# A change to a kernel

A Trainium2 kernel in raw Bass. Each change is traced through the code before it is run; then its result is given, and at the end why.

## The inputs

From the reference program:

~~~python
kernel_name = 'mk_sandwich_d1_jaxref_r8_9dc564'
~~~

The reference program's inputs, by name, type and shape:

~~~text
L0_attn_x: float32 [8, 256, 128]
L0_attn_W_qkv: float32 [128, 384]
L0_attn_b_qkv: float32 [384]
L0_attn_W_out: float32 [128, 128]
L0_attn_b_out: float32 [128]
L0_attn_rel_bias: float32 [257, 16]
L0_ffn_w1_w: float32 [512, 128]
L0_ffn_w1_s: float32 [512]
L0_ffn_w2_w: float32 [512, 128]
L0_ffn_w2_s: float32 [512]
L0_ffn_h1_w: float32 [512, 512]
L0_ffn_h1_s: float32 [512]
L0_ffn_h2_w: float32 [512, 512]
L0_ffn_h2_s: float32 [512]
L0_ffn_w3_w: float32 [128, 512]
L0_ffn_w3_s: float32 [128]
~~~

## The kernel

This version passes the check below. Parts that the changes do not touch are left out, as marked.

~~~python
import concourse.bass as bass
from concourse import mybir
from contextlib import ExitStack
F32 = mybir.dt.float32
F32R = mybir.dt.float32r
I32 = mybir.dt.int32
AX = mybir.AxisListType
ALU = mybir.AluOpType
ACT = mybir.ActivationFunctionType
B, S, D = 8, 256, 128
H, DK = 16, 8
HID = 512
# ... lines 13 to 21 left out
CH = 512
NCH = TOK // CH
TPC = CH // P
BPC = CH // S
NK = HID // P
PAIRS = H // 2
GROUPS = H // 4
# ... lines 29 to 33 left out
RANGES = 2
RPAIRS = PAIRS // RANGES
# ... lines 36 to 41 left out
UNITS = ((0, 2), (2, 2), (4, 4), (8, 4), (12, 4))
# ... lines 43 to 45 left out
BY_PE = (7,)
BY_DVE = (2, 5)
LAST_BY_DVE = (1, 2, 4, 5, 6)
LOW_AT_SLOT = {2 * s + k: 2 * i + k for i, s in enumerate(BY_PE) for k in range(2)}
# ... lines 50 to 60 left out
def build(nc, x, wq, wk, wv, bqk, brows, bv, wo, bo, ext, w1, s1, w2, s2, h1, h1s, h2, h2s, w3, w3s,
          ident_in, out):
    ctx = ExitStack()
    with ctx:
        def sb(name, shape, dt=F32):
            return ctx.enter_context(nc.sbuf_tensor(name, shape, dt))
        def sem(name):
            return ctx.enter_context(nc.semaphore(name))
        ident = sb("ident", [P, P])
        identr = sb("identr", [P, P], F32R)
        wq_sb = sb("wq_sb", [P, D])
        wk_sb = sb("wk_sb", [P, D])
        wv_sb = sb("wv_sb", [P, D])
        wo_sb = sb("wo_sb", [P, D])
        bq_sb = sb("bq_sb", [P, 2])
# ... lines 76 to 84 left out
        mhalf = sb("mhalf", [P, TPC])
        table_loaded = sb("table_loaded", [P, 1])
# ... lines 87 to 103 left out
        rows_at = lo_at + 2 * len(BY_PE) * WIN
        room = sb("room", [P, max(rows_at + 4 * PAIRS * S, 2 * NK * CH * SLOTS)], F32R)
        table_hi = room[:, hi_at:lo_at].rearrange("p (h c) -> p h c", h=H)
        table_lo = room[:, lo_at:rows_at].rearrange("p (h c) -> p h c", h=2 * len(BY_PE))
# ... lines 108 to 112 left out
        mx = sb("mx", [P, RANGES, TPB, 2, RPAIRS])
        mrow = sb("mrow", [2 * RPAIRS, RANGES, S], F32R)
        zeros = sb("zeros", [2 * PAIRS, S], F32R)
        ones = sb("ones", [2 * PAIRS, S], F32R)
        blank = sb("blank", [P, P], F32R)
# ... lines 118 to 120 left out
        oT = sb("oT", [P, 2, GROUPS, S])
# ... lines 122 to 132 left out
        gate = raw[:, :, :].rearrange("p h c -> p (h c)")[:, 0:2 * CH].rearrange("p (a n) -> p a n", a=2)
# ... lines 134 to 137 left out
        pv = ctx.enter_context(nc.psum_tensor("pv", [P, 512], F32))
        misc = ctx.enter_context(nc.psum_tensor("misc", [P, 512], F32))
        bank = [place[0][:, 0, :], place[0][:, 1, :], place[1][:, 0, :], place[1][:, 1, :],
                place[2][:, 0, :], place[2][:, 1, :], pv[:, :], misc[:, :]]
        TBANK, QBANK, KBANK, VBANK = (7, 7, 6, 7, 7), (None, 5, 6, 7, 7), (None, 4, 7, 7, 7), (6, 6, 6, 7, 7)
        T_AT, V_AT = (0, S, 0, 0, 0), (0, S, 0, 0, 0)
        GBANK = ((0, 1), (2, 3))
        A1_BANK = ((4, 5, 6, 0), (1, 2, 3, 4), (6, 4, 5, 0), (1, 2, 3, 6))
        A2_BANK = ((5, 6, 0, 1), (2, 3, 4, 5), (4, 5, 0, 1), (2, 3, 6, 4))
        Y3_BANK, BACK_BANK = (5, 0), (1, 2)
        def max_tile(i):
            return place[1 + i % 2 if i < PAIRS else i % 3]
        def score_tile(i):
            return place[i % 3]
        SHARED = PAIRS - 2
        q_dram = nc.dram_tensor("q_parts", (2, P, TOK), F32, kind="Internal").ap()
# ... lines 154 to 160 stand in the diff
        raw_in = [sem(f"raw_in{s}") for s in range(PAIRS)]
        scales_in = sem("scales_in")
        ffn_w_in = [sem(f"ffn_w_in{i}") for i in range(5)]
        const_set = sem("const_set")
        blank_set = sem("blank_set")
        bq_scaled = sem("bq_scaled")
        identr_set = sem("identr_set")
        ones_set = sem("ones_set")
        extra_in = sem("extra_in")
# ... lines 170 to 173 left out
        row_zeros = sem("row_zeros")
        row_w_set = [sem(f"row_w_set{i}") for i in range(2)]
# ... lines 176 to 186 left out
        xT_set = sem("xT_set")
# ... lines 188 to 195 left out
        rows_in = [[sem(f"rows_in{r}{p}") for p in range(2)] for r in range(RANGES)]
        mrow_in = [sem(f"mrow_in{r}") for r in range(RANGES)]
# ... lines 198 to 200 left out
        mrow_set = sem("mrow_set")
# ... lines 202 to 205 left out
        pv_ready = sem("pv_ready")
        oT_set = sem("oT_set")
# ... lines 208 to 253 left out
            return ffn_parts[:, slot, 0, k, :], ffn_parts[:, slot, 1, k, :]
        LAST = NCH - 1
        ZERO_DMAS = 2
        MROW_DMAS = 2
        PARTS_OUT = 4 * 16
        SECOND_DMAS = 8
        ROW_DMAS = 8
        POST_MOMENTS = 2 * NU
        scale = float(1.0 / DK ** 0.5)
# ... lines 263 to 269 stand in the diff
            return BY_DVE if b + 1 < B else LAST_BY_DVE
        def by_act(b):
            return tuple(s for s in range(PAIRS) if s not in BY_PE + by_dve(b))
        def biases_by(by, b, s):
            return sum(len(by(n)) for n in range(b)) + sum(i <= s for i in by(b))
        def wait_max_place(eng, i):
            if 2 <= i < PAIRS:
                eng.wait_ge(ms_read, i - 1)
            elif i == PAIRS:
                eng.wait_ge(ms_read, PAIRS)
            elif i > PAIRS:
                eng.wait_ge(exp_done, i - PAIRS)
        def wait_score_place(eng, i):
            if i == 0:
                eng.wait_ge(rows_set, 2 * PAIRS)
            elif i == 1:
                eng.wait_ge(ms_read, PAIRS - 1)
            elif i + SHARED < B * PAIRS:
# ... lines 288 to 296 stand in the diff
                copy(to, src).then_inc(row_w_set[i], 1)
        def load_table(eng, s):
            eng.dma_start(raw[:, 2 * s:2 * s + 2, :],
                          bass.AP(tensor=ext.tensor, offset=2 * s * EXT,
                                  ap=[[1, P], [EXT, 2], [1, WIN]])).then_inc(raw_in[s], 16)
        def send_mrow(eng, b, r):
            eng.wait_ge(mrow_set, b * RANGES + r + 1)
            for half in range(2):
                to = 64 * half + KROWS
                eng.dma_start(q_rows[to:to + 1, b % 2, r * RPAIRS:(r + 1) * RPAIRS, :].bitcast(F32),
                              mrow[half * RPAIRS:(half + 1) * RPAIRS, r, :].bitcast(F32)).then_inc(mrow_in[r], 16)
        @block.sync
        def _(sp):
            xv = x.rearrange("(t p) d -> p t d", p=P)
            def load_x(u):
                first, tiles = UNITS[u]
                sp.dma_start(xs[:, first:first + tiles, :], xv[:, first:first + tiles, :]).then_inc(x_in[u], 16)
            load_x(0)
            sp.dma_start(ident[:, :], ident_in).then_inc(ident_loaded, 16)
            load_x(1)
            load_table(sp, 0)
            load_x(2)
            load_table(sp, 1)
            load_table(sp, 2)
            sp.wait_ge(ones_set, 2)
            for half in range(2):
                to = 64 * half + KROWS
                for rows, src in ((q_rows, zeros), (k_rows, ones)):
                    sp.dma_start(rows[to:to + 1, 1, :, :].bitcast(F32), src[0:PAIRS, :].bitcast(F32)).then_inc(extra_in, 16)
# ... lines 326 to 332 stand in the diff
                sp.dma_start(bass.AP(tensor=dram.tensor, offset=dram.offset + first * plane,
                                     ap=[[row, P], [step * plane, 2], [1, src.shape[-1]]]),
                             bass.AP(tensor=src.tensor, offset=src.offset,
                                     ap=[[at, P], [0, 2], [1, src.shape[-1]]])).then_inc(done, 16)
            def store_parts(u):
                first, tiles = UNITS[u]
                tok = slice(first * P, (first + tiles) * P)
                for i, dram in enumerate((q_dram, k_dram)):
                    sp.wait_ge(qk_hi_set, (u - 1) * 2 + i + 1)
                    hi = qk_hi[u][:, i, :].bitcast(F32)
                    if i == 0:
                        sp.dma_start(dram[0, :, tok], hi).then_inc(parts_out[u], 16)
                    else:
                        store_twice(dram[:, :, tok], 0, 2, hi, parts_out[u])
                    sp.wait_ge(qk_lo_set, (u - 1) * 2 + i + 1)
                    sp.dma_start(dram[1, :, tok], qk_lo[u][:, i, :].bitcast(F32)).then_inc(parts_out[u], 16)
            def row_dmas(b, first, pairs, done):
                for half in range(2):
                    for rows, dram, second in ((q_rows, q_dram, 0), (k_rows, k_dram, 1)):
                        for n in range(2):
                            to = 64 * half + n * 2 * DK
                            src = bass.AP(tensor=dram.tensor,
                                          offset=n * second * P * TOK + (half * HALF + first) * TOK + b * S,
                                          ap=[[H * TOK, 2 * DK], [TOK, pairs], [1, S]])
                            sp.dma_start(rows[to:to + 2 * DK, b % 2, first:first + pairs, :].bitcast(F32),
                                         src).then_inc(done, 16)
            def load_rows(b, r):
                if b % BPC == 0 and r == 0:
                    sp.wait_ge(parts_out[UNIT_OF[b]], PARTS_OUT)
                for half in range(2):
                    to = 64 * half + KROWS
                    sp.dma_start(q_rows[to:to + 1, b % 2, r * RPAIRS:(r + 1) * RPAIRS, :].bitcast(F32),
# ... lines 365 to 380 stand in the diff
                        sp.dma_start(dst, src).then_inc(scales_in, 16)
                if 1 <= b <= len(matrices):
                    at, src = matrices[b - 1]
                    sp.dma_start(w_lo[:, at:at + src.shape[-1]], src).then_inc(ffn_w_in[b - 1], 16)
                if b + 2 < B:
                    sp.wait_ge(st_ready, b * PAIRS + RPAIRS)
                    load_rows(b + 2, 0)
                if b == 0:
                    for dst, src in ((wo_sb[:, :], wo), (bo_bc[:, :], bo.broadcast_to((P, D)))):
                        sp.dma_start(dst, src).then_inc(out_w_in, 16)
                    store_parts(3)
                if b + 1 < B:
                    send_mrow(sp, b + 1, 0)
                if b == 3:
                    store_parts(4)
                if b + 2 < B:
                    sp.wait_ge(st_ready, b * PAIRS + PAIRS)
                    load_rows(b + 2, 1)
            ov = out.rearrange("(t p) d -> p t d", p=P)
            for c in range(NCH + 1):
                first, tiles = (c * TPC, TPC) if c < LAST else (LAST * TPC + (c - LAST) * TPB, TPB)
                sp.wait_ge(out_set, c + 1)
                sp.dma_start(ov[:, first:first + tiles, :], xs[:, first:first + tiles, :]).then_inc(out_done, 16)
            sp.wait_ge(out_done, (NCH + 1) * 16)
        @block.gpsimd
        def _(pool):
            nc.gpsimd.memset(mhalf[:, :], -0.5).then_inc(const_set, 1)
            nc.gpsimd.memset(zeros[:, :].bitcast(F32), 0.0).then_inc(ones_set, 1)
            nc.gpsimd.memset(ones[:, :].bitcast(F32), 1.0).then_inc(ones_set, 1)
            nc.gpsimd.memset(row_w, 0.0).then_inc(row_zeros, 1)
            nc.gpsimd.memset(vx[:, :, :, DK:VC], 1.0).then_inc(const_set, 1)
            pool.wait_ge(const_set, 2)
            def inv_std(n, width, at=0):
                pool.wait_ge(var_set, n)
                nc.gpsimd.tensor_tensor(rstd[:, at:at + width], mv[:, at:at + width, 1], mhalf[:, 0:width],
                                        ALU.pow).then_inc(rstd_set, 1)
            def x_inv_std(u):
                inv_std(u + 1, UNITS[u][1], UNITS[u][0])
            def table_high(s):
                pool.wait_ge(raw_in[s], 16)
# ... lines 421 to 439 stand in the diff
                if piece * WPIECE < 4 * CH:
                    pool.wait_ge(parts_out[3], PARTS_OUT)
                elif piece * WPIECE < 8 * CH:
                    pool.wait_ge(parts_out[4], PARTS_OUT)
                if piece == 0:
                    pool.wait_ge(xnT_ready, NU)
                    nc.gpsimd.memset(w_low_all_0, 1.0).then_inc(w_low_all_0_set, 1)
                if piece + 1 == WPIECES:
# ... lines 448 to 461 left out
                nc.gpsimd.tensor_tensor(w_low_all_0, w_low_all_0, is_0 if last else is_0.bitcast(F32),
                                        ALU.mult).then_inc(w_low_all_0_set, 1)
            for b in range(B):
# ... lines 465 to 467 left out
                for piece in SPLIT_AT[b]:
# ... lines 469 to 488 left out
        def _(dve):
            nc.vector.memset(blank[:, :].bitcast(F32), 0.0).then_inc(blank_set, 1)
            def moments(src, tiles, base, at=0):
                for t in range(tiles):
                    last = nc.vector.bn_stats(stats[:, t, :], src(t))
# ... lines 494 to 501 left out
            def normalize(dst, src, t, at=0):
                return nc.vector.tensor_scalar(dst, src, mv[:, at + t, 0:1], rstd[:, at + t:at + t + 1],
                                               ALU.subtract, ALU.mult)
            def x_moments(u):
                first, tiles = UNITS[u]
                dve.wait_ge(x_in[u], 16)
                moments(lambda t: xs[:, first + t, :], tiles, u * 2, first)
            def x_normalize(u):
                first, tiles = UNITS[u]
                dve.wait_ge(rstd_set, u + 1)
                if u >= 3:
                    dve.wait_ge(xnT_ready, 2 if u == 3 else 4)
                for t in range(tiles):
                    last = normalize(x_norm[u][:, t, :], xs[:, first + t, :], t, first)
                last.then_inc(xn_set, 1)
            def q_and_k_low(u, i):
                dve.wait_ge(qk_hi_set, (u - 1) * 2 + (i + 1))
                src = bank[(QBANK, KBANK)[i][u]][:, 0:UNITS[u][1] * P].rearrange("p (b n) -> p b n", n=S)
                nc.vector.scalar_tensor_tensor(
                    out=qk_lo[u][:, i, :].rearrange("p (b n) -> p b n", n=S),
                    in0=reverse_rows(src) if i == 0 else src, scalar=bq_sb[:, i:i + 1],
                    in1=qk_hi[u][:, i, :].bitcast(F32).rearrange("p (b n) -> p b n", n=S),
                    op0=ALU.add, op1=ALU.subtract).then_inc(qk_lo_set, 1)
            def keep_v(u):
                first, tiles = UNITS[u]
                dve.wait_ge(v_ready, u + 1)
                if u == 0:
                    dve.wait_ge(const_set, 2)
                    dve.wait_ge(bv_in, 16)
                nc.vector.tensor_tensor(
                    vx[:, first:first + tiles, :, 0:DK],
                    bank[VBANK[u]][:, V_AT[u]:V_AT[u] + tiles * P].rearrange("p (t h d) -> p t h d", t=tiles, h=H),
# ... lines 534 to 546 stand in the diff
            dve.wait_ge(brows_scaled, 1)
# ... lines 548 to 562 stand in the diff
                    mx[:, s // RPAIRS, :, :, s % RPAIRS].rearrange("p i k -> p k i"),
                    max_tile(b * PAIRS + s)[:, :, :].rearrange("p k (i n) -> p k i n", i=TPB),
                    AX.X, ALU.max, negate=True).then_inc(ms_read, 1)
            def write_bias(i):
                wait_score_place(dve, i)
                nc.vector.tensor_copy(score_tile(i)[:, :, :].rearrange("p k (j n) -> p k j n", j=2),
                                      pair_windows(raw[:, :, :], i % PAIRS)).then_inc(bias_set_dve, 1)
            base = POST_MOMENTS
            def weigh(b, it):
# ... lines 572 to 576 left out
                nc.vector.tensor_tensor(
                    on[:, it, :].rearrange("p (h d) -> p h d", h=H), heads[:, :, 0:DK],
                    rsum[:, :].rearrange("p (h o) -> p h o", o=1).broadcast_to((P, H, DK)),
                    ALU.mult).then_inc(on_set, 1)
# ... lines 581 to 602 left out
                    dve.wait_ge(zT_ready, b)
                for t in range(TPB):
                    last = normalize(z[:, t, :], xs[:, b * TPB + t, :], t)
                last.then_inc(z_set, 1)
            def z_low(b):
                dve.wait_ge(z_hi_set, b + 1)
                tok = slice(b * S, (b + 1) * S)
                nc.vector.tensor_tensor(z_parts[:, 1, tok], misc[:, 0:S], z_parts[:, 0, tok].bitcast(F32),
                                        ALU.subtract).then_inc(z_lo_set, 1)
# ... lines 612 to 625 stand in the diff
                dve.wait_ge(w_low_top_set, 1)
                nc.vector.tensor_scalar(w_low_top[:, :], w_low_top[:, :], 0.0, None,
                                        ALU.is_equal).then_inc(w_low_top_set, 1)
            def any_low():
                dve.wait_ge(w_low_row, 1)
                nc.vector.tensor_reduce(w_low_any[:, :], misc[0:1, 0:P], AX.X, ALU.max).then_inc(w_low_any_set, 1)
            for b in range(B):
                for s in range(PAIRS):
                    if b + 1 < B:
# ... lines 635 to 641 left out
                    if b == 0:
                        if s in (2, 3):
                            q_and_k_low(3, s - 2)
                        if s == 4:
                            keep_v(3)
                        if s == 6:
                            x_moments(4)
                        if s == 7:
                            x_normalize(4)
                    if b > 0:
# ... lines 652 to 661 left out
                        if s == 6:
                            second_norm(b - 1)
                            if b in (2, 3):
                                q_and_k_low(4, b - 2)
# ... lines 666 to 678 left out
            def gate_product(c, k):
# ... lines 680 to 684 left out
                nc.vector.scalar_tensor_tensor(
                    out=act_f[:, G_HALF[c], k, :], in0=bank[GBANK[k % 2][1]], scalar=hs[:, 1, k:k + 1],
                    in1=gate[:, k % 2, :], op0=ALU.mult, op1=ALU.mult).then_inc(gate_set, 1)
# ... lines 688 to 760 left out
            last_moments(1)
            last_norm(1)
            layer_low(3, 1, (0, 1, 2))
            last_moments(2)
            layer_low(3, 1, (3,))
            last_norm(2)
            for half in range(2):
                end_moments(half)
            for half in range(2):
# ... lines 770 to 777 stand in the diff
            act.wait_ge(const_set, 1)
            nc.scalar.activation(table_loaded[:, :], mhalf[:, 0:1], ACT.Exp)
            def keep_xT(u):
                act.wait_ge(xnT_ready, u + 1)
                if u == 4:
                    act.wait_ge(v_ready, 4)
                nc.scalar.copy(xT_of[u], bank[TBANK[u]][:, T_AT[u]:T_AT[u] + UNITS[u][1] * P]).then_inc(xT_set, 1)
            def q_and_k_high(u, i):
                act.wait_ge((q_ready, k_ready)[i], u)
                src = bank[(QBANK, KBANK)[i][u]][:, 0:UNITS[u][1] * P].rearrange("p (b n) -> p b n", n=S)
                nc.scalar.activation(qk_hi[u][:, i, :].rearrange("p (b n) -> p b n", n=S),
                                     reverse_rows(src) if i == 0 else src, ACT.Identity,
                                     bias=bq_sb[:, i:i + 1]).then_inc(qk_hi_set, 1)
            def row_bank(s, i):
                return bank[s % 2][:, i * S:(i + 1) * S]
            def take(s):
                act.wait_ge(row_ready, s + 1)
                if s > 1:
                    act.wait_ge(row_less, s - 1)
                for i in range(2):
                    nc.scalar.activation(taken[s % 2][:, i, :], row_bank(s, i), ACT.Identity,
                                         scale=brows_sb[:, i, PAIRS:PAIRS + 1],
                                         bias=low_bias[:, i, s:s + 1]).then_inc(taken_set, 1)
            def keep_rows(s):
                act.wait_ge(row_less, s + 1)
                for i, rows in enumerate((q_rows, k_rows)):
# ... lines 804 to 809 stand in the diff
            take(0)
            keep_xT(1)
            take(1)
            keep_rows(0)
            act.wait_ge(bq_scaled, 2)
# ... lines 815 to 833 stand in the diff
                if not (b == 0 and s < PRING):
                    act.wait_ge(pv_ready, b * GROUPS + ((s - PRING) // 2 + 1))
                nc.scalar.activation(probs[:, s % PRING, :, :, :].rearrange("p k j n -> p (k j n)"),
                                     score_tile(b * PAIRS + s)[:, :, :].rearrange("p k n -> p (k n)"),
                                     ACT.Exp).then_inc(exp_done, 1)
            def write_bias(i):
                wait_score_place(act, i)
                nc.scalar.copy(score_tile(i)[:, :, :].rearrange("p k (j n) -> p k j n", j=2),
                               pair_windows(raw[:, :, :], i % PAIRS)).then_inc(bias_set, 1)
            def keep_weighted(b, g):
                act.wait_ge(pv_ready, b * GROUPS + (g + 1))
                nc.scalar.copy(oT[:, b % 2, g, :], reverse(pv[:, 0:S])).then_inc(oT_set, 1)
            def keep_onT(b):
                act.wait_ge(onT_ready, b + 1)
                nc.scalar.copy(onT[:, :], misc[:, 0:S]).then_inc(onT_set, 1)
            def keep_zT(b):
                act.wait_ge(zT_ready, b + 1)
                nc.scalar.copy(z_parts[:, 0, b * S:(b + 1) * S], misc[:, 0:S]).then_inc(z_hi_set, 1)
            write_bias(0)
            for b in range(B):
                for s in range(PAIRS):
                    ahead = b * PAIRS + s + 1
                    if ahead < B * PAIRS and ahead % PAIRS in by_act(ahead // PAIRS):
                        write_bias(ahead)
                    probabilities(b, s)
                    if s == 0:
# ... lines 860 to 867 stand in the diff
                        if s in (2, 3):
                            q_and_k_high(3, s - 2)
                    if s == 3 and b > 0:
                        keep_onT(b - 1)
                    if s == 5 and b + 1 < B:
                        minus_max(b + 1, 0)
                    if s >= 2 and s % 2 == 0:
                        keep_weighted(b, s // 2 - 1)
                    if s == 6:
                        if b == 1:
                            keep_xT(4)
                        if b in (2, 3):
                            q_and_k_high(4, b - 2)
                    if s == 7 and b > 0 and b + 1 < B:
                        if b == 1:
# ... lines 883 to 890 stand in the diff
                act.wait_ge(up_ready, n + 1)
                if n >= 2:
                    act.wait_ge(gate_set, n - 1)
                nc.scalar.activation(gate[:, k % 2, :], bank[GBANK[k % 2][0]], ACT.Silu,
                                     scale=hs[:, 0, k:k + 1]).then_inc(silu_done, 1)
            def gate_high(c, k):
                act.wait_ge(gate_set, c * NK + (k + 1))
                nc.scalar.copy(parts_of(G_SLOT[c], k)[0], act_f[:, G_HALF[c], k, :]).then_inc(g_hi_act, 1)
            def layer(c, i, outputs=range(NK)):
# ... lines 900 to 902 left out
                for k in outputs:
# ... lines 904 to 911 left out
                    nc.scalar.activation(tile, bank[at[c][k]], ACT.Gelu, scale=hs[:, 2 + i, k:k + 1]).then_inc(done, 1)
                    act.wait_ge(done, c * NK + (k + 1))
                    nc.scalar.copy(parts_of(slot[c], k)[0], tile).then_inc(hi_set, 1)
# ... lines 915 to 917 left out
            def keep_y3(c, first=False):
# ... lines 919 to 921 left out
                nc.scalar.copy(xn[:, :, :].rearrange("p t d -> p (t d)"), bank[7]).then_inc(y3_set, 1)
# ... lines 923 to 926 left out
            def table_ahead(function):
                nc.scalar.activation(table_loaded[:, :], mhalf[:, 0:1], function)
# ... lines 929 to 943 left out
            table_ahead(ACT.Silu)
# ... lines 945 to 966 left out
        def _(pe):
            mm = nc.tensor.matmul
            def stream(o, weights, columns, count):
                for _ in range(count):
                    mm(o[:, 0:2 * P], weights[:, :], windows(columns[:, :], 0, 0, 2, P), start=True, stop=True,
                       skip_group_check=True)
            def x_T(u):
                pe.wait_ge(xn_set, u + 1)
                for t in range(UNITS[u][1]):
                    at = T_AT[u] + t * P
                    last = nc.tensor.transpose(bank[TBANK[u]][:, at:at + P], x_norm[u][:, t, :], ident[:, :])
                last.then_inc(xnT_ready, 1)
            def q_and_k(u, i):
                w, ready = ((wq_sb, q_ready), (wk_sb, k_ready))[i]
                mm(bank[(QBANK, KBANK)[i][u]][:, 0:UNITS[u][1] * P], w[:, :], xT_of[u], start=True,
                   stop=True).then_inc(ready, 1)
            def v(u):
                for t in range(UNITS[u][1]):
                    at = V_AT[u] + t * P
                    last = mm(bank[VBANK[u]][:, at:at + P], xT_of[u][:, t * P:(t + 1) * P], wv_sb[:, :],
                              start=True, stop=True)
                last.then_inc(v_ready, 1)
            pe.wait_ge(blank_set, 1)
            stream(bank[3], blank, blank, 28)
            pe.wait_ge(ident_loaded, 16)
            x_T(0)
            stream(bank[5], blank, blank, 3)
            def row_products(s):
# ... lines 995 to 1002 stand in the diff
            def row_lows(s):
                pe.wait_ge(taken_set, 2 * s + 2)
                mm(bank[s % 2].rearrange("p (a n) -> p a n", a=2), minus_ident[:, :], taken[s % 2], start=False,
                   stop=True, skip_group_check=True).then_inc(row_less, 1)
            pe.wait_ge(xT_set, 1)
            row_products(0)
            x_T(1)
            pe.wait_ge(minus_set, 1)
            row_products(1)
            row_lows(0)
            pe.wait_ge(xT_set, 2)
            q_and_k(1, 0)
            q_and_k(1, 1)
# ... lines 1016 to 1049 left out
            def scores(b, s):
                if s % RPAIRS == 0:
                    pe.wait_ge(mrow_in[s // RPAIRS], (b + 1) * MROW_DMAS * 16)
                tile = score_tile(b * PAIRS + s)
                if s in BY_PE:
                    wait_score_place(pe, b * PAIRS + s)
                elif s in by_dve(b):
                    pe.wait_ge(bias_set_dve, biases_by(by_dve, b, s))
                else:
                    pe.wait_ge(bias_set, biases_by(by_act, b, s))
                for j in range(2):
                    for half in range(2):
                        last = mm(tile[:, half, j * S:(j + 1) * S],
                                  rows(k_rows, b, half, s)[:, j * P:(j + 1) * P], rows(q_rows, b, half, s),
                                  start=(s in BY_PE and j == 0), stop=False, skip_group_check=True)
                if s not in BY_PE:
                    last.then_inc(st_ready, 1)
            def score_bias(b, s):
                if b == 0:
                    pe.wait_ge(table_lo_set, BY_PE.index(s) + 1)
                for half in range(2):
                    for part in (table_hi[:, 2 * s + half, :], table_lo[:, LOW_AT_SLOT[2 * s + half], :]):
                        last = mm(score_tile(b * PAIRS + s)[:, half, :], identr[:, :], windows(part, 0, P, 2, S),
                                  start=False, stop=True, skip_group_check=True)
                last.then_inc(st_ready, 1)
            def weighted(b, g):
                pe.wait_ge(exp_done, b * PAIRS + (2 * g + 2))
                if g == 0:
                    pe.wait_ge(v_set, max(UNIT_OF[b] + 1, 3))
                if b * GROUPS + g > 0:
                    pe.wait_ge(oT_set, b * GROUPS + g)
                for j in range(2):
                    for r in range(4):
                        last = mm(pv[32 * r:32 * r + VC, 0:S], vx[:, b * TPB + j, 4 * g + r, :],
                                  probs[:, (2 * g + r // 2) % PRING, r % 2, j, :], start=(j == 0), stop=(j == 1))
                last.then_inc(pv_ready, 1)
            def back(b, it):
                if it == 0:
                    pe.wait_ge(oT_set, b * GROUPS + GROUPS)
                else:
                    pe.wait_ge(on_set, b * TPB + it)
                for g in range(GROUPS):
                    last = nc.tensor.transpose(misc[:, g * P:(g + 1) * P], oT[:, b % 2, g, it * P:(it + 1) * P],
# ... lines 1093 to 1111 left out
            for s in range(PAIRS):
# ... lines 1113 to 1120 left out
                if s == 3:
                    pe.wait_ge(v_set, 2)
                    x_T(2)
                if s == 4:
                    pe.wait_ge(xT_set, 3)
                    maxima_T(0, 0)
                    q_and_k(2, 0)
                if s == 6:
                    pe.wait_ge(mrow_set, 1)
                    q_and_k(2, 1)
            pe.wait_ge(qk_lo_set, 3)
            v(2)
# ... lines 1133 to 1144 stand in the diff
                        if b > 1:
                            pe.wait_ge(z_lo_set, b - 1)
                        if b == 0:
                            pe.wait_ge(qk_lo_set, 4)
                        maxima_T(b, 1)
                    else:
                        if s % 2 == 0:
                            weighted(b, s // 2 - 1)
                    if b > 0:
                        if s == 1:
                            pe.wait_ge(mrow_set, b * RANGES + 2)
# ... lines 1156 to 1160 left out
                        if s == 4:
# ... lines 1162 to 1164 left out
                            if not more:
# ... lines 1166 to 1169 left out
                    if b == 0:
                        if s == 1:
                            pe.wait_ge(mrow_set, 2)
                            x_T(3)
                        if s == 2:
                            pe.wait_ge(xT_set, 4)
                            q_and_k(3, 0)
                        if s == 3:
                            pe.wait_ge(qk_lo_set, 5)
                            q_and_k(3, 1)
# ... lines 1180 to 1195 stand in the diff
                        else:
                            pe.wait_ge(y_read, b)
                        maxima_T(b + 1, 0)
                    if s == 7 and b > 0 and more:
                        if b == 1:
                            pe.wait_ge(xT_set, 5)
                        elif b in (2, 3):
                            pe.wait_ge(qk_lo_set, 5 + b)
                        elif b == 4:
                            pe.wait_ge(v_set, 5)
# ... lines 1206 to 1211 stand in the diff
                w = w_hi[:, weight]
                mm(o, w, hi, start=first, stop=False)
                done = mm(o, w, lo, start=False, stop=last and exact)
                if not exact:
                    mm(o, w_lo[:, weight], hi.bitcast(F32), start=False, stop=False)
                    done = mm(o, w_lo[:, weight], lo.bitcast(F32), start=False, stop=last)
                return done
            def columns(at, j, k, width):
                return slice(at + j * width + k * P, at + j * width + (k + 1) * P)
            def gate(c, k, exact):
                zc = [z_parts[:, a, c * CH:(c + 1) * CH] for a in range(2)]
                if c == 3 and k < 2:
                    pe.wait_ge(a2_set, (4, 6)[k])
                elif c * NK + k >= 2:
                    pe.wait_ge(gate_set, c * NK + k - 1)
                product(bank[GBANK[k % 2][0]], columns(W1, 0, k, HID), zc, exact)
                product(bank[GBANK[k % 2][1]], columns(W2, 0, k, HID), zc, exact).then_inc(up_ready, 1)
# ... lines 1229 to 1279 left out
            def last_tokens_back(half):
                pe.wait_ge(a2_set, 2 * NK + 4 + half)
                pe.wait_ge(last_y3T_set[half], 1)
                for t in range(TPB):
                    at = half * S + t * P
                    last = nc.tensor.transpose(bank[BACK_BANK[half]][:, t * P:(t + 1) * P], xT[:, at:at + P],
                                               ident[:, :])
                last.then_inc(last_back[half], 1)
            def whole(layer, c, exact, outputs=range(NK)):
# ... lines 1289 to 1295 stand in the diff
                gate(1, 2, exact)
                layer1(0, 0, exact)
                pe.wait_ge(z_lo_set, B - 1)
                back(B - 1, 0)
                gate(1, 3, exact)
                gate(2, 0, exact)
                layer1(0, 1, exact)
                back(B - 1, 1)
                whole(gate, 2, exact, (1, 2))
                layer1(0, 2, exact)
                gate(2, 3, exact)
                heads_T(B - 1)
                layer1(0, 3, exact)
                whole(layer1, 1, exact, (0, 1))
                project(B - 1)
                whole(layer1, 1, exact, (2, 3))
                whole(layer2, 0, exact)
# ... lines 1313 to 1315 left out
                whole(layer2, 1, exact, (1, 2, 3))
# ... lines 1317 to 1319 left out
                whole(gate, 3, exact, (0, 1))
                layer1(2, 0, exact)
                tokens_back(0)
                whole(gate, 3, exact, (2, 3))
                whole(layer1, 2, exact, (1, 2, 3))
                layer3(1, exact)
                whole(layer1, 3, exact)
                whole(layer2, 2, exact, (0, 1))
                tokens_back(1)
                whole(layer2, 2, exact, (2, 3))
                whole(layer2, 3, exact, (0, 1))
                layer3(2, exact)
                whole(layer2, 3, exact, (2,))
                tokens_back(2)
                whole(layer2, 3, exact, (3,))
# ... lines 1335 to 1346 left out
def kernel(**inputs):
# ... lines 1348 to 1365 left out
        for half in range(2):
# ... lines 1367 to 1372 left out
    arrays = {
        "x": a["attn_x"].reshape(TOK, D),
        "wq": by_dim(w[:, 0:D]), "wk": by_dim(w[:, D:2 * D]), "wv": by_slot(w[:, 2 * D:3 * D]),
        "bqk": np.concatenate([by_dim(bqkv[None, 0:D]).T, by_dim(bqkv[None, D:2 * D]).T], axis=1),
# ... lines 1377 to 1392 left out
~~~

## The check

Each version is built for the chip and then run in the instruction-level simulator with its race detector on. The run must end, and the outputs must be finite and agree with the reference within bounds. A version can fail by a data race, a semaphore race, a deadlock, NaN or inf, wrong values, a read of memory that it has not written, or a refusal by the build. The simulator fills memory that was never written with NaN and refuses most reads of bytes that still belong to an earlier tile.

## Change 1, to the kernel above

~~~diff
--- before.py
+++ after.py
@@ -154,7 +154,7 @@
         k_dram = nc.dram_tensor("k_parts", (3, P, TOK), F32, kind="Internal").ap()
         x_in = [sem(f"x_in{u}") for u in range(NU)]
         ident_loaded = sem("ident_loaded")
-        qk_w_in = sem("qk_w_in")
+        qk_w_in = [sem(f"qk_w_in{i}") for i in range(3)]
         wv_in = sem("wv_in")
         bv_in = sem("bv_in")
         out_w_in = sem("out_w_in")
@@ -263,7 +263,7 @@
         def matrix_of(piece):
             return sum(piece * WPIECE >= at for at in (W2, W_H1, W_H2, W3))
         WPIECES = WCOLS // WPIECE
-        SPLIT_AT = ((), (0,), (1,), (2, 3), (4, 5, 6, 7), (8, 9, 10), (), ())
+        SPLIT_AT = ((), (0,), (1,), (2, 3), (4, 5, 6), (7, 8, 9), (10,), ())
         def wait_gate_low(eng, c, k):
             eng.wait_ge((g_lo_pool, g_lo_dve)[k % 2], c * (NK // 2) + k // 2 + 1)
         def by_dve(b):
@@ -288,9 +288,9 @@
                 eng.wait_ge(ms_read, i + SHARED + 1)
             else:
                 eng.wait_ge(exp_done, i - 2)
-        def spread_weights(copy, i):
+        def spread_weights(copy, i, halves=range(2)):
             weights = (wq_sb, wk_sb)[i][:, :]
-            for half in range(2):
+            for half in halves:
                 src = bass.AP(tensor=weights.tensor, offset=weights.offset + half * PAIRS,
                               ap=[list(weights.ap[0]), [1, PAIRS], [0, PARTS], [H, DK]])
                 to = row_w[:, i, :, 64 * half:64 * half + KROWS].rearrange("p s (a d) -> p s a d", a=PARTS)
@@ -326,7 +326,8 @@
             load_table(sp, 3)
             load_table(sp, 4)
             load_x(3)
-            load_table(sp, 5)
+            for s in range(5, PAIRS):
+                load_table(sp, s)
             def store_twice(dram, first, step, src, done):
                 plane, row = dram.ap[0][0], dram.ap[1][0]
                 at = src.ap[0][0]
@@ -365,16 +366,14 @@
                                  zeros[0:RPAIRS, :].bitcast(F32)).then_inc(rows_in[r][b % 2], 16)
                 row_dmas(b, r * RPAIRS, RPAIRS, rows_in[r][b % 2])
             store_parts(1)
-            load_table(sp, 6)
             sp.wait_ge(parts_out[1], PARTS_OUT)
             row_dmas(1, 0, PAIRS, second_rows_in)
-            load_table(sp, 7)
             load_x(4)
+            send_mrow(sp, 0, 0)
             store_parts(2)
             matrices = ((W1, w1), (W2, w2), (W_H1, h1), (W_H2, h2), (W3, w3))
             for b in range(B):
-                if b > 0:
-                    send_mrow(sp, b, 1)
+                send_mrow(sp, b, 1)
                 if b == 1:
                     for dst, src in ((hs[:, 0, :], s1), (hs[:, 1, :], s2), (hs[:, 2, :], h1s), (hs[:, 3, :], h2s),
                                      (w3s_sb[:, :], w3s)):
@@ -421,19 +420,20 @@
                 nc.gpsimd.tensor_copy(table_hi[:, 2 * s:2 * s + 2, :],
                                       raw[:, 2 * s:2 * s + 2, :]).then_inc(table_hi_pool, 1)
             x_inv_std(0)
-            pool.wait_ge(qk_w_in, 48)
+            pool.wait_ge(qk_w_in[1], 16)
             pool.wait_ge(row_zeros, 1)
             spread_weights(nc.gpsimd.tensor_copy, 1)
             x_inv_std(1)
             x_inv_std(2)
             for s in range(PAIRS):
                 table_high(s)
+                if s == 5:
+                    x_inv_std(3)
             for i, s in enumerate(BY_PE):
                 pool.wait_ge(table_hi_pool, s + 1)
                 nc.gpsimd.tensor_tensor(table_lo[:, 2 * i:2 * i + 2, :], raw[:, 2 * s:2 * s + 2, :],
                                         table_hi[:, 2 * s:2 * s + 2, :].bitcast(F32),
                                         ALU.subtract).then_inc(table_lo_set, 1)
-            x_inv_std(3)
             x_inv_std(4)
             def split_weights(piece):
                 pool.wait_ge(ffn_w_in[matrix_of(piece)], 16)
@@ -534,13 +534,13 @@
                     bv_bc[:, :].rearrange("p (o h d) -> p o h d", o=1, h=H).broadcast_to((P, tiles, H, DK)),
                     ALU.add).then_inc(v_set, 1)
             x_moments(0)
-            dve.wait_ge(qk_w_in, 48)
+            dve.wait_ge(qk_w_in[0], 16)
             nc.vector.tensor_scalar(wq_sb[:, :], wq_sb[:, :], scale, None, ALU.mult).then_inc(bq_scaled, 1)
-            nc.vector.tensor_scalar(bq_sb[:, 0:1], bq_sb[:, 0:1], scale, None, ALU.mult).then_inc(bq_scaled, 1)
+            x_moments(1)
+            x_normalize(0)
             dve.wait_ge(row_zeros, 1)
             dve.wait_ge(bq_scaled, 1)
-            spread_weights(nc.vector.tensor_copy, 0)
-            x_normalize(0)
+            spread_weights(nc.vector.tensor_copy, 0, (0,))
             dve.wait_ge(brows_in, 16)
             nc.vector.tensor_scalar(brows_sb[:, 0, 0:PAIRS], brows_sb[:, 0, 0:PAIRS], scale, None,
                                     ALU.mult).then_inc(brows_scaled, 1)
@@ -548,15 +548,15 @@
             nc.vector.tensor_tensor(low_bias[:, :, :], brows_sb[:, :, 0:PAIRS],
                                     brows_sb[:, :, PAIRS:PAIRS + 1].broadcast_to((P, 2, PAIRS)),
                                     ALU.mult).then_inc(low_bias_set, 1)
-            x_moments(1)
+            x_normalize(1)
             dve.wait_ge(ident_loaded, 16)
             nc.vector.tensor_scalar(minus_ident[:, :], ident[:, :], -1.0, None, ALU.mult).then_inc(minus_set, 1)
+            dve.wait_ge(qk_w_in[2], 16)
+            nc.vector.tensor_scalar(bq_sb[:, 0:1], bq_sb[:, 0:1], scale, None, ALU.mult).then_inc(bq_scaled, 1)
             nc.vector.tensor_copy(identr[:, :], ident[:, :]).then_inc(identr_set, 1)
-            x_normalize(1)
             x_moments(2)
             q_and_k_low(1, 0)
             q_and_k_low(1, 1)
-            x_normalize(2)
             def maxima(b, s):
                 dve.wait_ge(ms_ready, b * PAIRS + s + 1)
                 nc.vector.tensor_reduce(
@@ -612,14 +612,18 @@
             for s in range(PAIRS):
                 maxima(0, s)
                 if s == 0:
+                    x_normalize(2)
                     keep_v(0)
                 if s == 1:
                     keep_v(1)
-                if s in (4, 5):
-                    q_and_k_low(2, s - 4)
+                if s == 2:
+                    x_moments(3)
+                if s == 3:
+                    x_normalize(3)
+                if s == 6:
+                    q_and_k_low(2, 0)
+            q_and_k_low(2, 1)
             keep_v(2)
-            x_moments(3)
-            x_normalize(3)
             def largest_low():
                 dve.wait_ge(w_low_all_0_set, WPIECES + 1)
                 nc.vector.tensor_reduce(w_low_top[:, :], w_low_all_0, AX.X, ALU.min).then_inc(w_low_top_set, 1)
@@ -770,8 +774,8 @@
                 end_norm(half)
         @block.scalar
         def _(act):
-            for dst, src in ((wq_sb, wq), (wk_sb, wk), (bq_sb, bqk)):
-                act.dma_start(dst[:, :], src).then_inc(qk_w_in, 16)
+            for i, (dst, src) in enumerate(((wq_sb, wq), (wk_sb, wk), (bq_sb, bqk))):
+                act.dma_start(dst[:, :], src).then_inc(qk_w_in[i], 16)
             act.dma_start(brows_sb[:, :, :].rearrange("p a s -> p (a s)"), brows).then_inc(brows_in, 16)
             act.dma_start(wv_sb[:, :], wv).then_inc(wv_in, 16)
             act.dma_start(bv_bc[:, :], bv.broadcast_to((P, D))).then_inc(bv_in, 16)
@@ -804,6 +808,9 @@
                     src = row_bank(s, i)
                     nc.scalar.activation(rows[:, 0, s, :], reverse(src) if i == 0 else src, ACT.Identity,
                                          bias=brows_sb[:, i, s:s + 1]).then_inc(rows_set, 1)
+            act.wait_ge(row_zeros, 1)
+            act.wait_ge(bq_scaled, 1)
+            spread_weights(nc.scalar.copy, 0, (1,))
             keep_xT(0)
             act.wait_ge(brows_scaled, 1)
             act.wait_ge(low_bias_set, 1)
@@ -815,19 +822,21 @@
             q_and_k_high(1, 0)
             q_and_k_high(1, 1)
             keep_rows(1)
-            for s in range(2, PAIRS):
+            for s in range(2, PAIRS - 2):
                 take(s)
                 keep_rows(s)
-                if s == 5:
-                    keep_xT(2)
             def minus_max(b, r):
                 act.wait_ge(mT_ready, b * RANGES + r + 1)
                 if b > 0:
                     act.wait_ge(mrow_in[r], b * MROW_DMAS * 16)
                 nc.scalar.copy(mrow[:, r, :], misc[0:2 * RPAIRS, 0:S]).then_inc(mrow_set, 1)
+            keep_xT(2)
+            take(PAIRS - 2)
+            minus_max(0, 0)
+            keep_rows(PAIRS - 2)
+            take(PAIRS - 1)
             q_and_k_high(2, 0)
-            minus_max(0, 0)
-            send_mrow(act, 0, 0)
+            keep_rows(PAIRS - 1)
             q_and_k_high(2, 1)
             def probabilities(b, s):
                 act.wait_ge(st_ready, b * PAIRS + (s + 1))
@@ -860,8 +869,6 @@
                         if b > 0:
                             keep_weighted(b - 1, GROUPS - 1)
                         minus_max(b, 1)
-                        if b == 0:
-                            send_mrow(act, 0, 1)
                     if b == 0:
                         if s == 1:
                             keep_xT(3)
@@ -883,8 +890,8 @@
                             for u in range(1, 3):
                                 act.wait_ge(parts_out[u], PARTS_OUT)
                         keep_zT(b - 1)
+            nc.scalar.activation(table_loaded[:, :], mhalf[:, 0:1], ACT.Silu)
             keep_weighted(B - 1, GROUPS - 1)
-            nc.scalar.activation(table_loaded[:, :], mhalf[:, 0:1], ACT.Silu)
             act.wait_ge(scales_in, 80)
             def gate_silu(c, k):
                 n = c * NK + k
@@ -995,8 +1002,7 @@
                 if s > 1:
                     pe.wait_ge(rows_set, 2 * (s - 1))
                 for i in range(2):
-                    if s == 0:
-                        pe.wait_ge(row_w_set[i], 2)
+                    pe.wait_ge(row_w_set[i], 2)
                     last = mm(bank[s % 2][:, i * S:(i + 1) * S], row_w[:, i, s, :], xT_of[0], start=(i == 0), stop=False,
                               skip_group_check=True)
                 last.then_inc(row_ready, 1)
@@ -1133,12 +1139,27 @@
             for b in range(B):
                 more = b + 1 < B
                 for s in range(PAIRS):
-                    scores(b, s)
+                    if more or s not in BY_PE:
+                        scores(b, s)
+                    if s == 6 and 1 <= b <= 4:
+                        pe.wait_ge(mrow_set, b * RANGES + 3)
+                        if b == 1:
+                            x_T(4)
+                        if b == 2:
+                            pe.wait_ge(xT_set, 5)
+                        if b in (2, 3):
+                            q_and_k(4, b - 2)
+                        if b == 4:
+                            v(4)
                     if more:
                         max_scores(b + 1, s)
                         max_bias(b + 1, s)
-                    if s in BY_PE:
+                    if s in BY_PE and more:
                         score_bias(b, s)
+                    if s + 1 in BY_PE and not more:
+                        scores(b, s + 1)
+                        score_bias(b, s + 1)
+                        stream(pv[:, S:2 * S], blank, blank, 2)
                     if s == 0:
                         if b > 0:
                             weighted(b - 1, GROUPS - 1)
@@ -1180,16 +1201,6 @@
                         if s == 4:
                             pe.wait_ge(qk_lo_set, 6)
                             v(3)
-                    if s == 6 and 1 <= b <= 4:
-                        pe.wait_ge(mrow_set, b * RANGES + 3)
-                        if b == 1:
-                            x_T(4)
-                        if b == 2:
-                            pe.wait_ge(xT_set, 5)
-                        if b in (2, 3):
-                            q_and_k(4, b - 2)
-                        if b == 4:
-                            v(4)
                     if s == 5 and more:
                         if b == 0:
                             pe.wait_ge(v_set, 4)
@@ -1206,6 +1217,7 @@
                         else:
                             pe.wait_ge(mrow_set, b * RANGES + 3)
                         norm_T(b - 1)
+            stream(pv[:, S:2 * S], blank, blank, 8)
             weighted(B - 1, GROUPS - 1)
             def product(o, weight, x, exact, first=True, last=True):
                 hi, lo = x
@@ -1289,7 +1301,9 @@
                 for k in outputs:
                     layer(c, k, exact)
             def ffn(exact):
-                whole(gate, 0, exact, (0, 1, 2))
+                whole(gate, 0, exact, (0, 1))
+                stream(pv[:, S:2 * S], blank, blank, 6)
+                gate(0, 2, exact)
                 norm_T(B - 2)
                 gate(0, 3, exact)
                 whole(gate, 1, exact, (0, 1))
~~~

### Trace

1. Hunks in order.
- `qk_w_in` becomes three semaphores.
- `SPLIT_AT` regroups pieces 4 to 10.
- `spread_weights` gains `halves`.
- SP loads tables 5 to 7 before `store_parts(1)`; it takes over `send_mrow(0,0)` and `send_mrow(0,1)`.
- Pool waits `qk_w_in[1]`; `x_inv_std(3)` moves after `table_high(5)`.
- DVE prologue reordered: only half 0 of `row_w[:,0]`, `bq_sb` scaled later, units 2 and 3 moved into the `maxima(0,s)` loop.
- ACT: one semaphore per DMA, half 1 of `row_w[:,0]`, prologue reordered, Silu load moved.
- PE: `row_w_set` wait on every `s`; unit-4 block moved before `max_scores`; last batch issues slot 7 early; three new `stream` calls into `pv[:, S:2*S]`.

2. Weight semaphores. Each has one DMA of 16: index 0 is `wq_sb` (DVE waits), 1 is `wk_sb` (Pool waits), 2 is `bq_sb` (DVE waits). ACT reads both `bq_sb` columns after `bq_scaled >= 2`, whose second increment follows `wait_ge(qk_w_in[2], 16)`. PE's `q_and_k(1,1)` reads `wk_sb` after `row_w_set[1] >= 2`, which Pool raises after its wait. `q_and_k(1,0)` reads scaled `wq_sb` after `row_w_set[0] >= 2`, both increments behind `bq_scaled >= 1`. That wait is met first by the `wq_sb` scaling, several DVE instructions ahead of the other increment.

3. `row_w_set[0]` now gets one increment from DVE and one from ACT; the printed wait is 2, the total, so no choice of increments exists. The halves write columns 0.. and 64.. of width `KROWS`, disjoint as `to = 64*half + KROWS` implies. Both wait `row_zeros`. `nc.scalar.copy` takes `[P, PAIRS, PARTS, DK]`, three free dims with one zero step, SBUF to SBUF; `write_bias` on ACT already uses three free dims. Whether ACT's output dtype suits `row_w` rests on its left-out declaration.

4. Does DVE read `bq_sb[:,0:1]` after its own scaling? `q_and_k_low(1,0)` waits `qk_hi_set >= 1`, from ACT after `bq_scaled >= 2`. Ordered. `stats` reuse between `x_moments(0)` and `x_moments(1)` depends on lines 494 to 501, left out; `mv` and `rstd` are indexed by `first`, so units are disjoint.

5. Prologue liveness, Pool and DVE. Pool order: inv_std 0, spread, inv_std 1, 2, `table_high(0..5)`, inv_std 3, `table_high(6,7)`. `x_inv_std(3)` needs `var_set >= 4`, from `x_moments(3)` after `maxima(0,2)`. Those maxima need tables of early slots, produced before the stall. `x_normalize(3)` after `maxima(0,3)` waits `rstd_set >= 4` (needs `raw_in[5]`, issued by SP after only `ones_set`) and `xnT_ready >= 2` (from `x_T(1)`). `x_T(2)` at PE `s == 3` needs `xn_set >= 3` and `v_set >= 2`, given at DVE `s == 0` and `s == 1`. No cycle among these.

6. Prologue liveness, ACT and PE. ACT order: take/keep 2..5, `keep_xT(2)`, `take(6)`, `minus_max(0,0)`, `keep_rows(6)`, `take(7)`, `q_and_k_high(2,0)`, `keep_rows(7)`, `q_and_k_high(2,1)`.
- Earlier, `keep_xT(2)` followed `keep_rows(5)` as now, so rows up to 5 precede `x_T(2)`, and `xT_set >= 3` at PE `s == 4` precedes ACT's `take(6)` in both versions.
- `minus_max(0,0)` needs `maxima_T(0,0)` at PE `s == 4`; it now stands before `keep_rows(6)` and `take(7)`. A cycle needs PE to wait on `taken_set >= 16` or `rows_set >= 14` before `maxima_T(0,0)`.
- `row_products(7)` waits `rows_set >= 12`, from `keep_rows(5)`; `row_products(6)` waits 10. `take(6)` needs `row_products(6)`, whose `rows_set >= 10` comes from `keep_rows(4)`, ahead of `take(6)` on ACT.
- Where `row_lows(7)` stands is in lines 1113 to 1120, left out. If it stood before the `s == 4` block, `take(7)` behind `minus_max(0,0)` would block. The rows run about two ahead of `s` (`x_T(2)` at `s == 3` is kept after rows 5), which places `row_lows(7)` near `s == 5`; the printed lines show no cycle.

7. PSUM in that stretch. `maxima_T(0,0)` writes `misc`; `q_and_k(2,0)` writes bank 6; `q_and_k(2,1)` writes bank 7 after `mrow_set >= 1`, so after ACT's read of `misc`. DVE's `q_and_k_low(2,0)` reads bank 6 after `qk_hi_set >= 3`; `v(2)` overwrites bank 6 after `qk_lo_set >= 3`. `q_and_k_low(2,0)` moved to after `maxima(0,6)`, and `(2,1)` after `maxima(0,7)`; PE waits 3 only after its loop and 4 at batch 0 slot 0. ACT's `keep_rows(7)` precedes `q_and_k_high(2,1)`, needing `row_lows(7)` inside PE's loop. All resolvable.

8. SP. `send_mrow(0,0)` waits `mrow_set >= 1` and blocks `store_parts(2)` behind it; `minus_max(0,0)` needs nothing from SP later than that. `send_mrow(0,1)` waits `mrow_set >= 2`, from ACT at batch 0, `s == 0`, which needs `scores(0,0)`, hence `mrow_in[0] >= 32`, already sent. `mrow_in[r]` reuse: batch 1's send waits `mrow_set >= 3` or 4, and `minus_max(1,r)` waits `mrow_in[r] >= 32` first, so the 32 cannot be mixed. Counts stay two DMAs per batch and range.

9. `SPLIT_AT` keeps pieces 0..10 in order; 7 and 10 move later, each behind `ffn_w_in`. What consumes piece 10 is in left-out lines; Pool reaches it at batch 6, before the FFN.

10. Unit-4 block. It keeps `wait_ge(mrow_set, b*RANGES+3)` (5, 7, 9, 11) and writes bank 7. It passes ahead of `max_scores(b+1,6)`, `max_bias(b+1,6)`, `weighted(b,2)` and nothing printed for `misc`. `minus_max(b+1,0)` sits at ACT `s == 5`, after `maxima_T(b+1,0)` at PE `s == 5`; no dependence on the skipped work. `x_T(4)` needs `xn_set >= 5`, from batch 0.

11. Last batch. `scores(7,7)` and `score_bias(7,7)` run at `s == 6`, once; `st_ready` still increments 63 then 64. Index 63 uses `place[0]`; `63 + SHARED >= 64`, so the wait is `exp_done >= 61`, the Exp of index 60, the same tile. `mrow_in[1]` was awaited at `s == 4`.

12. New streams into `pv`, bank 6, all 128 partitions; `o[:, 0:2*P]` is 256 columns, matching `S`. Does ACT read the bank meanwhile? The Trainium skill, PSUM — Partial Sum Buffer, states that two engines in one bank and quadrant collide even on disjoint columns.
- First stream, b=7, s=6: last `pv` write was `weighted(7,1)` at `s == 4`, raising `pv_ready` to 30. ACT runs `keep_weighted(7,1)` after `probabilities(7,4)` (`exp_done` 61) and before `probabilities(7,5)`.
- PE's waits before the stream: `scores(7,6)` (slot 6 is in `LAST_BY_DVE`) waits `bias_set_dve` for index 62, and DVE's `write_bias(62)` waited `exp_done >= 60`. `scores(7,7)` waits `exp_done >= 61`.
- Both values come from ACT instructions ahead of `keep_weighted(7,1)`, so neither shows that copy complete. `oT_set >= 30` is awaited only in `weighted(7,2)`, after the stream.
- Another closing wait? At `s == 5`, `scores(7,5)` is the printed block that runs, and it waits `bias_set_dve` for index 61, for which DVE waited `exp_done >= 59`; lines 1156 to 1169 cover `s` 1 to 4, partly left out, with a `not more` branch at `s == 4`. A wait there would have to follow ACT's copy, such as an increment after `exp_done` 61; ACT's `keep_onT(6)` at `s == 3` precedes it. No printed line orders the stream's write of bank 6 with `nc.scalar.copy(oT[...], reverse(pv[:, 0:S]))`.
- The reverse order also fails: the copy waits only `pv_ready >= 30`.

13. Second stream: follows `weighted(7,2)` (`pv_ready` 31) with no printed wait at `s == 7`; ACT's `keep_weighted(7,2)` reads `pv` as soon as 31 and `probabilities(7,6)` are done. `oT_set >= 31` comes after the eight matmuls. Unordered again. Third stream: `keep_weighted(7,3)` against PE after `gate(0,1)`; `gate` waits nothing for c = 0 and k < 2, so ordering rests on left-out lines. The `start=True` bit clearing is harmless: each `weighted` restarts with `start=(j == 0)`.

14. Weighing. Steps 2 to 11 close on printed lines, with lines 1113 to 1120 unseen. Steps 12 and 13 give TensorE writes into bank 6 unordered with ScalarE reads of the same bank on other columns. Bytes are disjoint, so values would be unaffected if only addresses counted; the check lists bank conflicts as races. The forecast is a data race at the first stream in batch 7.

Verdict before the run: it fails with a data race (chance of passing: 38 in 100).

### Result

The version failed with a data race.

~~~text
PsumBankConflict: PSUM bank conflict (core 0): PE WRITE(pv) and the earlier Activation READ(pv) both use PSUM bank 6, partitions 0-31, and nothing orders them: the earlier instruction is Activation instruction #210 and engine PE is only synchronized with Activation instructions through #209.
Prior Instruction I-1820 : ACT TensorCopy wait:S[pv_ready]>=30 out=[dt.float32@oT_set+1280:[[2048, 128], [1, 256]]] in=[dt.float32@pv_set+255:[[512, 128], [-1, 256]]]  update:S[oT_set]++1
Current Instruction I-3602 :  PE Matmult out=[dt.float32@pv_set+256:[[512, 128], [1, 256]]] in=[dt.float32r@blank_set:[[128, 128], [0, 2], [1, 128]], dt.float32r@blank_set:[[128, 128], [1, 128]]] start_tensor_calc=True stop_tensor_calc=True tile_size=(128, 128) tile_position=(0, 0) 
~~~

## Trying a fix

Step 12 found this: `PE Matmult` I-3602 is the stream at batch 7, slot 6; ACT I-1820, waiting `pv_ready` 30, is `keep_weighted(7, 1)`, Activation #210. The repair is `oT_set` 30 there, and 31 and 32 before the streams in step 13.

~~~diff
--- before.py
+++ after.py
@@ -1160,4 +1160,5 @@
                         scores(b, s + 1)
                         score_bias(b, s + 1)
+                        pe.wait_ge(oT_set, b * GROUPS + s // 2 - 1)
                         stream(pv[:, S:2 * S], blank, blank, 2)
                     if s == 0:
@@ -1218,4 +1219,5 @@
                             pe.wait_ge(mrow_set, b * RANGES + 3)
                         norm_T(b - 1)
+            pe.wait_ge(oT_set, B * GROUPS - 1)
             stream(pv[:, S:2 * S], blank, blank, 8)
             weighted(B - 1, GROUPS - 1)
@@ -1303,4 +1305,5 @@
             def ffn(exact):
                 whole(gate, 0, exact, (0, 1))
+                pe.wait_ge(oT_set, B * GROUPS)
                 stream(pv[:, S:2 * S], blank, blank, 6)
                 gate(0, 2, exact)
~~~

Each stream now follows ACT's copy of the preceding group, and each later copy waits for a `pv_ready` raised after the stream. The first two waits repeat what the following `weighted` asks, so they add no cycle; the third needs only `pv_ready` 32, already issued. Only ACT raises `oT_set`, in order. The remaining risk is a later fault that this race hid, in the reordered end or in left-out lines. Chance of passing: 88 in 100.

The patched version passed the check.

The run confirms the first wait; the race it ended had hidden the two later streams, so neither of their waits was tested alone, and the patched version was not run on a chip. This is a cure: all three streams keep their place and count, and each starts after the copy before it. What it gives up is filler running during that copy. That the third wait is needed rests partly on left-out lines.

## Why change 1 failed

The rule that decides the case is in the Trainium skill, PSUM — Partial Sum Buffer: two engines must not use one bank and quadrant at once, whatever the columns. In the passing kernel `pe.wait_ge(oT_set, b * GROUPS + g)` in `weighted` protected the copies of groups 1 and 2, and the change put the first two streams ahead of that wait. The third stream stands after the last `weighted`, so no wait of that kind comes between it and the copy of group 3.

By that page, an overlap on a chip gives status 1004 and mostly wrong reads into `oT` (not run).

The trace in hindsight. Step 12 decided it, and the result bears it out. Two clauses of step 14 are false. The printed check does not list bank conflicts; only the result shows that one counts as a data race. Steps 2 to 11 do not close on printed lines with only lines 1113 to 1120 unseen, since steps 3, 4 and 9 themselves name other left-out lines.

Step 13's second unordered stream was never reported, since the run stopped at the first; the patched version orders it. The third stream's order rested on left-out lines; the patched version adds a wait there too, and it was likely unordered before.

Steps 3, 4, 6 and 9 also rested on left-out lines, and step 6 guessed the place of `row_lows(7)`. Its clause that rows up to 5 precede `x_T(2)` does not follow either: the printed order puts `keep_rows(5)` before `keep_xT(2)` on ACT, which says nothing of PE's `x_T(2)`. The patched version keeps those lines and passed, which settles these doubts for the simulator only.

To carry over. When filler matmuls are added into unused columns of a PSUM tensor in raw Bass, find every ScalarE or VectorE access to that bank in a quadrant that the filler writes, and check that semaphore waits put each one wholly before the filler or wholly after it; disjoint columns in one bank and quadrant do not separate the engines.
